# A change to a kernel

A Trainium2 kernel in raw Bass. Each change is traced through the code before it is run; then its result is given, and at the end why.

## The inputs

From the reference program:

~~~python
kernel_name = 'mk_prb_d1_jaxref_r8_5b982f'
~~~

The reference program's inputs, by name, type and shape:

~~~text
L0_attn_x: float32 [2, 512, 512]
L0_attn_wq_w: float32 [512, 512]
L0_attn_wq_b: float32 [512]
L0_attn_wk_w: float32 [16, 512]
L0_attn_wk_b: float32 [16]
L0_attn_wv_w: float32 [16, 512]
L0_attn_wv_b: float32 [16]
L0_attn_wo_w: float32 [512, 512]
L0_attn_wo_b: float32 [512]
L0_ffn_w_gate: float32 [8, 170, 64]
L0_ffn_w_up: float32 [8, 170, 64]
L0_ffn_w_down: float32 [8, 64, 170]
~~~

## The kernel

This version passes the check below. Parts that the changes do not touch are left out, as marked.

~~~python
import numpy as np
import concourse.bass as bass
from concourse import mybir
from contextlib import ExitStack
FP32 = mybir.dt.float32
BF16 = mybir.dt.bfloat16
FP16 = mybir.dt.float16
ALU = mybir.AluOpType
ACT = mybir.ActivationFunctionType
AX = mybir.AxisListType
P = 128
B, T, D = 2, 512, 512
TOK = B * T
NT = TOK // P
TT = T // P
DC = D // P
H, HD = 32, 16
VW = 2 * HD
J, OD, HID = 8, D // 8, 170
F = J * HID
MF = -(-F // P)
FL = F - (MF - 1) * P
GH = 4
NG = B * H // GH
GB = NG // B
GW = GH * T
NB = T // 32
PAIRS = [(0, 0), (0, 1), (0, 2), (1, 0), (1, 1), (2, 0)]
BANDS = len(PAIRS) * HD
ROWS = BANDS + 2
KV = BANDS + HD
QSLOTS = 2
Q_BANK = 2
TAIL = 5
SLOTS = 4
BLOCKS = [(kc, t) for kc in range(TT) for t in range(kc, TT)]
NBLK = len(BLOCKS)
WIDTH = [(TT - kc) * P for kc in range(TT)]
START = [GH * sum(WIDTH[:kc]) for kc in range(TT)]
PW = GH * sum(WIDTH)
DIAG = [s for s, (kc, t) in enumerate(BLOCKS) if kc == t]
UNITS = [(1, (0, 1, 2, 3), 2), (0, (0, 1, 2, 3), 4), (2, (0, 1), 1), (2, (2, 3), 1), (3, (0, 1), 1), (3, (2, 3), 1)]
NU = len(UNITS)
UNIT_AT = {0: 0, 2: 1, 3: 2, 5: 3, 7: 4, 9: 5}
DOWN_BANK = 7
EARLY = 2
MDT_AT = {6: (0, 3), 7: (3, 6), 8: (6, 9), 9: (9, MF)}
ROWS_AT = {10 + NU * g + n: (g, n) for g in range(EARLY) for n in range(NU)}
MAXIMA_EARLY = {18: 0}
BY_ACT = (2, 3)
BUILT = [0, DC, 2 * DC - len(BY_ACT), 3 * DC - 2 * len(BY_ACT)]
EXPANDED_AT = {2: (0, 0), 3: (0, 1), 4: (1, 0), 5: (1, 1)}
DOWN_EVEN = [{4: (0, 1), 5: (1, 2), 6: (2, 3), 8: (3, 4), 9: (4, 5)},
             {1: (5, 6), 2: (6, 7), 4: (7, 8), 5: (8, 9), 6: (9, 10), 7: (10, MF)}]
DOWN_ODD = [{0: (0, 1), 1: (1, 2), 2: (2, 3), 4: (3, 4), 5: (4, 5), 6: (5, 6), 8: (6, 7), 9: (7, 8)},
            {0: (8, 9), 1: (9, 10), 2: (10, MF)}]
DOWN_STEPS = 3 * NT // 2
DOWN_ADDED = {3 * j + a: (2 * j + b - 1, n) for j in range(NT // 2) for a, b, n in ((1, 1, 4), (3, 2, 2))}
MAXIMA_AT = 2
SUMS_AT = 3
SUMS_BANK = 6
OUT_BANK = 7
OUT_AT = {k: [(s, k - DOWN_STEPS, c) for c, s in enumerate((4, 6, 8)) if k - DOWN_STEPS < TT]
             + [(1, k - DOWN_STEPS - 1, DC - 1) for _ in range(k > DOWN_STEPS)] for k in range(DOWN_STEPS, NG + 1)}
LATE_AT = {NG - 2: [(4, 4, 0), (5, 4, 1), (6, 5, 0), (7, 5, 1), (8, 6, 0), (9, 6, 1)],
           NG - 1: [(0, 7, 0), (2, 7, 1), (5, 4, 2), (7, 5, 2)],
           NG: [(0, 6, 2), (2, 7, 2)]}
TILE_SETS = (slice(0, 2), slice(2, TT), slice(TT, NT))
EPS = 1e-5
WARM_UPS = 19
XS = 1024.0
HS = 0.125
MASKED = -1e30
def build(nc, x, wqT, wkvT, woT, bq, bkv, bo, wg, wu, wd, signs, bands, out):
    ctx = ExitStack()
    with ctx:
        def sb(name, shape, dt=FP32):
            return ctx.enter_context(nc.sbuf_tensor(name, shape, dt))
        def sem(name):
            return ctx.enter_context(nc.semaphore(name))
        x_sb = sb("x_sb", [P, NT, D])
        early = sb("early", [P, 2 * TT * D + F])
# ... lines 83 to 86 left out
        xnT = sb("xnT", [P, DC, TOK])
        attnT = xnT
        mdT = sb("mdT", [P, MF, D], FP16)
        xhl = sb("xhl", [P, 2, DC, TOK], FP16)
        xhi, xlo = xhl[:, 0], xhl[:, 1]
        wkv_sb = sb("wkv_sb", [P, DC, KV])
        wo_sb = sb("wo_sb", [P, DC, D])
        bq_sb = sb("bq_sb", [P, DC])
        bkv_sb = sb("bkv_sb", [KV, 1])
        bo_sb = sb("bo_sb", [P, D])
        signs_sb = sb("signs_sb", [P, 2, DC, J])
        bands_sb = sb("bands_sb", [BANDS, 2])
        raw = sb("raw", [P, max(3 * F, SLOTS * GW // 2)])
        qstack = raw[0:ROWS, 0:SLOTS * GW // 2].bitcast(BF16)
        mgu = sb("mgu", [P, 2, DC, F], FP16)
# ... lines 102 to 105 left out
        zeros = hbuf[:, 0, 0, 0:T]
        ends = [hbuf[:, w, TAIL:MF].rearrange("p m t -> p (m t)") for w in range(2)]
        rest_words = ends[0].bitcast(FP32)
        qrest = [rest_words[:, u * T:(u + 1) * T] for u in range(6)] + [xn[:, u, :] for u in range(2)]
        qlow = ends[1].bitcast(BF16)[:, 0:4 * T].rearrange("p (s r t) -> p s r t", s=QSLOTS, r=2)
        qhigh = ends[1].bitcast(BF16)[:, 4 * T:12 * T].rearrange("p (u t) -> p u t", u=B * DC)
        kvf = early[0:KV, 2 * D:2 * D + TOK]
        kfirst = early[0:BANDS, TT * D:TT * D + TOK // 2].bitcast(BF16)
        krest = early[0:BANDS, TT * D + TOK // 2:TT * D + TOK // 2 + TOK]
        kcast = early[0:BANDS, TT * D + 3 * TOK // 2:TT * D + 2 * TOK].bitcast(BF16)
        kstack = sb("kstack", [ROWS, TOK], BF16)
        v_sb = sb("v_sb", [P, NT, VW])
        sig = sb("sig", [P, 2, T])
# ... lines 119 to 134 left out
        identf = sb("identf", [P, P])
# ... lines 136 to 138 left out
        negm = sb("negm", [P, 2, GH, TT])
        mparts = sb("mparts", [P, 2, 2, GH * TT], BF16)
        mrows = sb("mrows", [2 * GH * TT, 2, P], BF16)
        rden = sb("rden", [P, 2, NB])
        ps = ctx.enter_context(nc.psum_tensor("ps", [P, 8, 512], FP32))
        q_dram = nc.dram_tensor("q_parts", [3, D, TOK], BF16, kind="Internal").ap()
        m_dram = nc.dram_tensor("minus_maxima", [NG, 2 * GH * TT, P], BF16, kind="Internal").ap()
        x_ld = [sem(f"x_ld{i}") for i in range(NT // 2)]
        wq_ld, wkv_ld, wo_ld, small_ld = sem("wq_ld"), sem("wkv_ld"), sem("wo_ld"), sem("small_ld")
        raw_ld = [sem(f"raw_ld{i}") for i in range(3)]
        filled, consts, zeros_ready = sem("filled"), sem("consts"), sem("zeros_ready")
        stats_done, mv_done, vare_ready, rstd_ready = sem("stats_done"), sem("mv_done"), sem("vare_ready"), sem("rstd_ready")
        xn_ready, xt_ready, xnT_ready, xhi_ready, xlo_ready = (sem("xn_ready"), sem("xt_ready"), sem("xnT_ready"),
                                                               sem("xhi_ready"), sem("xlo_ready"))
        xb_ready = sem("xb_ready")
        q_ready, q1_ready, qr_ready, q2_ready, q3_ready = (sem("q_ready"), sem("q1_ready"), sem("qr_ready"), sem("q2_ready"),
                                                           sem("q3_ready"))
        q_out = [sem(f"q_out{i}") for i in range(B * DC)]
        k_ready, kf_ready, k1_ready, kr_ready, kc_ready, kstack_ready = (
            sem("k_ready"), sem("kf_ready"), sem("k1_ready"), sem("kr_ready"), sem("kc_ready"), sem("kstack_ready"))
        v_ready, vsb_ready = sem("v_ready"), sem("vsb_ready")
        wsum_ready, wsum_act, total_ready, schain, scales_ready = (sem("wsum_ready"), sem("wsum_act"), sem("total_ready"),
                                                                   sem("schain"), sem("scales_ready"))
        neg_done, tern_done, built, built_act = sem("neg_done"), sem("tern_done"), sem("built"), sem("built_act")
        thr_ready, bo_ld = sem("thr_ready"), sem("bo_ld")
        gate_ready, up_ready, sig_ready, gated_ready = sem("gate_ready"), sem("up_ready"), sem("sig_ready"), sem("gated_ready")
        hid_ready, hhi_ready, hlo_ready = sem("hid_ready"), sem("hhi_ready"), sem("hlo_ready")
# ... lines 166 to 177 left out
        def _(sp):
            x_t = x.rearrange("(n p) d -> p n d", p=P)
            def load_x(i):
                sp.dma_start(x_sb[:, 2 * i:2 * i + 2, :], x_t[:, 2 * i:2 * i + 2, :]).then_inc(x_ld[i], 16)
            def load_raw(i, w):
                sp.dma_start(raw[:, i * F:(i + 1) * F], w).then_inc(raw_ld[i], 16)
            def store_high(u):
                b, m = u // DC, u % DC
                sp.wait_ge(q1_ready, u + 1)
                sp.dma_start(q_dram[0, m * P:(m + 1) * P, b * T:(b + 1) * T], qhigh[:, u, :]).then_inc(q_out[u], 16)
            def store_low(u):
                b, m = u // DC, u % DC
                sp.wait_ge(q2_ready, u + 1)
                sp.wait_ge(q3_ready, u + 1)
                sp.dma_start(q_dram[1:3, m * P:(m + 1) * P, b * T:(b + 1) * T].rearrange("r p t -> p r t"),
                             qlow[:, u % QSLOTS]).then_inc(q_out[u], 16)
            load_x(0)
            load_x(1)
            load_x(2)
            load_x(3)
            sp.dma_start(wq_sb[:], wqT.rearrange("(c p) n -> p c n", p=P)).then_inc(wq_ld, 16)
            load_raw(0, wg)
            load_raw(1, wu)
            load_raw(2, wd)
            sp.dma_start(wo_sb[:], woT.rearrange("(c p) n -> p c n", p=P)).then_inc(wo_ld, 16)
            for u in range(B * DC):
                store_high(u)
            def load_stack(g):
                sp.wait_ge(q_out[g // 2], 32)
                for r, (part, _) in enumerate(PAIRS):
                    sp.dma_start(
                        qstack[r * HD:(r + 1) * HD, (g % SLOTS) * GW:(g % SLOTS + 1) * GW].rearrange("d (h t) -> d h t", h=GH),
                        q_dram[part, (g % GB) * GH * HD:(g % GB + 1) * GH * HD, (g // GB) * T:(g // GB + 1) * T]
                        .rearrange("(h d) t -> d h t", d=HD)).then_inc(stack_ld[g % 2], 16)
            def load_maxima(g):
                sp.wait_ge(mt_read, g + 1)
                sp.dma_start(m_dram[g], mrows[:, g % 2, :]).then_inc(mrow_st[g % 2], 16)
                sp.wait_ge(mrow_st[g % 2], 16 * (g // 2 + 1))
                sp.dma_start(qstack[BANDS:ROWS, (g % SLOTS) * GW:(g % SLOTS + 1) * GW],
                             m_dram[g].rearrange("(r s) q -> r (s q)", r=2)).then_inc(mrow_ld[g % 2], 16)
            out_t = out.rearrange("(n p) d -> p n d", p=P)
            def store(t):
                sp.wait_ge(y_ready, t + 1)
                sp.dma_start(out_t[:, t, :], x_sb[:, t, :]).then_inc(y_out, 16)
            store_low(0)
            store_low(1)
            sp.wait_ge(wsum_ready, 2)
            sp.wait_ge(wsum_act, 1)
            sp.wait_ge(tern_done, 3)
            load_stack(0)
            load_stack(1)
            store_low(2)
            sp.wait_ge(stack_ld[0], 16 * len(PAIRS))
            load_stack(2)
            store_low(3)
            sp.wait_ge(stack_ld[1], 16 * len(PAIRS))
            load_stack(3)
            for u in range(4, B * DC):
                store_low(u)
            load_maxima(0)
            for k in range(NG + 1):
                if SLOTS <= k + 3 < NG:
                    sp.wait_ge(cols_ready, NBLK * k)
                    load_stack(k + 3)
                if k + 1 < NG:
# ... lines 243 to 263 left out
            def rsqrt(t):
                pool.wait_ge(vare_ready, t.stop)
                nc.gpsimd.tensor_tensor(rstd[:, t], vare[:, t], half[:, t], ALU.pow).then_inc(rstd_ready, t.stop - t.start)
            def q_third(u):
                pool.wait_ge(qr_ready, u + 1)
                pool.wait_ge(q2_ready, u + 1)
                nc.gpsimd.tensor_tensor(qlow[:, u % QSLOTS, 1, :], qrest[u], qlow[:, u % QSLOTS, 0, :],
                                        ALU.subtract).then_inc(q3_ready, 1)
# ... lines 272 to 274 left out
            def hidden_low(m, b, rows):
                n = 2 * m + b
                pool.wait_ge(hid_ready, n + 1)
                pool.wait_ge(hhi_ready, n + 1)
                cols = slice(b * T, (b + 1) * T)
                nc.gpsimd.tensor_tensor(hbuf[0:rows, 1, m, cols], hid[0:rows, b, :],
                                        hbuf[0:rows, 0, m, cols], ALU.subtract).then_inc(hlo_ready, 1)
# ... lines 282 to 292 left out
            def zero_above(g, s):
                kc = BLOCKS[s][0]
                corner = (probs[g % 2][:, START[kc]:START[kc] + GH * WIDTH[kc]]
                          .rearrange("p (h w) -> p h w", h=GH)[:, :, 0:P])
                pool.wait_ge(exp_ready, NBLK * g + s + 1)
                nc.gpsimd.affine_select(out=corner, in_=corner, compare_op=ALU.is_ge, fill=0.0, base=0,
                                        pattern=[[0, GH], [1, P]], channel_multiplier=-1).then_inc(sel_ready, 1)
            def divide(g):
                pool.wait_ge(rden_ready, g + 1)
                if g >= 4:
                    pool.wait_ge(attnT_ready, g // 2 - 1)
                src = turned[:, g % 2, :].rearrange("p (n r) -> p n r", n=NB)[:, :, 0:HD]
                dst = means[:, g // 2 % 2, :].rearrange("p (n r) -> p n r", n=NB)[:, :, g % 2 * HD:(g % 2 + 1) * HD]
                nc.gpsimd.tensor_tensor(dst, src, rden[:, g % 2, :].unsqueeze(2).to_broadcast([P, NB, HD]),
                                        ALU.mult).then_inc(mean_ready, 1)
# ... lines 308 to 317 left out
        def _(act):
            act.dma_start(bq_sb[:], bq).then_inc(small_ld, 16)
            act.dma_start(bkv_sb[:], bkv).then_inc(small_ld, 16)
            act.dma_start(signs_sb[:].rearrange("p a c k -> p (a c k)"), signs).then_inc(small_ld, 16)
            act.dma_start(bands_sb[:], bands).then_inc(small_ld, 16)
            act.dma_start(wkv_sb[:], wkvT.rearrange("(c p) n -> p c n", p=P)).then_inc(wkv_ld, 16)
            act.dma_start(bo_sb[:], bo.rearrange("(a n) -> a n", a=1).to_broadcast([P, D])).then_inc(bo_ld, 16)
            def q_first(u):
                act.wait_ge(q_ready, u + 1)
                nc.scalar.activation(qhigh[:, u, :], ps[:, Q_BANK + u % DC, :], ACT.Identity,
                                     bias=bq_sb[:, u % DC:u % DC + 1]).then_inc(q1_ready, 1)
            def q_second(u):
                act.wait_ge(qr_ready, u + 1)
                if u >= QSLOTS:
                    act.wait_ge(q_out[u - QSLOTS], 32)
                nc.scalar.activation(qlow[:, u % QSLOTS, 0, :], qrest[u], ACT.Copy).then_inc(q2_ready, 1)
            def kv_full(b):
                act.wait_ge(k_ready, b + 1)
                nc.scalar.activation(kvf[:, b * T:(b + 1) * T], ps[0:KV, 6 + b, :], ACT.Identity,
                                     bias=bkv_sb[:, 0:1]).then_inc(kf_ready, 1)
            def k_first():
                act.wait_ge(kf_ready, B)
                nc.scalar.activation(kfirst, kvf[0:BANDS], ACT.Copy).then_inc(k1_ready, 1)
            def k_cast():
                act.wait_ge(kr_ready, 1)
                nc.scalar.activation(kcast, krest, ACT.Copy).then_inc(kc_ready, 1)
            def turned_x(n):
                act.wait_ge(xt_ready, n + 1)
                src = ps[:, n % 2, :].rearrange("p (c q) -> p c q", c=DC)
                nc.scalar.activation(xnT[:, :, n * P:(n + 1) * P], src, ACT.Copy).then_inc(xnT_ready, 1)
            def x_high(b):
                t = slice(b * T, (b + 1) * T)
                act.wait_ge(xnT_ready, (b + 1) * TT)
                for c in range(DC):
                    nc.scalar.activation(xhi[:, c, t], xnT[:, c, t], ACT.Copy, scale=XS).then_inc(xhi_ready, 1)
            def down_sum():
                act.wait_ge(raw_ld[2], 16)
                nc.scalar.activation(md[:, 0, :], raw[:, 2 * F:3 * F], ACT.Abs, accum_out=wsum[:, 2:3]).then_inc(wsum_act, 1)
            def expand(c, kind, dst, ks):
                for k in ks:
                    j = (2 * c) ^ k
                    last = nc.scalar.activation(dst[:, c, k * HID:(k + 1) * HID], tern[:, j * HID:(j + 1) * HID], ACT.Copy,
                                                scale=signs_sb[:, kind, c, k:k + 1])
                if ks[-1] == J - 1:
                    last.then_inc(built_act, 1)
            def expand_down(n):
                if n in EXPANDED_AT:
                    c, part = EXPANDED_AT[n]
                    act.wait_ge(tern_done, 3)
                    expand(BY_ACT[c], 1, md, range(part * J // 2, (part + 1) * J // 2))
            for n in range(TT):
                turned_x(n)
            x_high(0)
            act.wait_ge(small_ld, 16 * 4)
            q_first(0)
            q_first(1)
# ... lines 374 to 378 left out
            x_high(1)
            for u in range(4, B * DC):
                q_first(u)
            act.wait_ge(tern_done, 2)
            for c in BY_ACT:
                expand(c, 0, mu, range(J))
            for b in range(B):
                kv_full(b)
            def sigmoid(m, b, rows):
                n = 2 * m + b
                act.wait_ge(gate_ready, n + 1)
                nc.scalar.activation(sig[0:rows, b, :], ps[0:rows, 2 * b, :], ACT.Sigmoid,
                                     scale=gscale[0:rows, 0:1]).then_inc(sig_ready, 1)
            def hidden_high(m, b, rows):
                n = 2 * m + b
                cols = slice(b * T, (b + 1) * T)
                act.wait_ge(hid_ready, n + 1)
                nc.scalar.activation(hbuf[0:rows, 0, m, cols], hid[0:rows, b, :],
                                     ACT.Copy).then_inc(hhi_ready, 1)
            act.wait_ge(scales_ready, 1)
            sigmoid(0, 0, P)
            q_second(0)
            k_first()
            hidden_high(0, 0, P)
            sigmoid(0, 1, P)
            q_second(1)
            k_cast()
            hidden_high(0, 1, P)
            def copy_down(m):
                rows = P if m < MF - 1 else FL
                act.wait_ge(mdt_ready, m + 1)
                nc.scalar.activation(mdT[0:rows, m, :], ps[0:rows, 4 + m % 4, 0:D // 2].bitcast(FP16),
                                     ACT.Copy).then_inc(mdT_ready[0], 1)
            for m in range(1, MF):
                if m == TAIL:
                    act.wait_ge(q3_ready, B * DC)
                for b in range(B):
                    rows = P if m < MF - 1 else FL
                    sigmoid(m, b, rows)
                    if B * m + b < B * DC:
                        q_second(B * m + b)
                    expand_down(B * m + b)
                    hidden_high(m, b, rows)
                    for a in range(*MDT_AT.get(B * m + b, (0, 0))):
                        if a % 2 == 0:
                            copy_down(a)
            def exponent(g, s):
                kc, t = BLOCKS[s]
                dst = (probs[g % 2][:, START[kc]:START[kc] + GH * WIDTH[kc]]
                       .rearrange("p (h w) -> p h w", h=GH)[:, :, (t - kc) * P:(t - kc + 1) * P])
                act.wait_ge(cols_ready, NBLK * g + s + 1)
                if s == 0 and g >= 2:
                    act.wait_ge(pv_ready, g - 1)
                nc.scalar.activation(dst, ps[:, 4 + s % 2, :].rearrange("p (h q) -> p h q", h=GH), ACT.Exp,
                                     scale=float(HD) ** -0.5).then_inc(exp_ready, 1)
            act.wait_ge(built, BUILT[3])
            act.wait_ge(up_ready, 2 * MF)
            for k in range(NG):
                for s in range(NBLK):
                    exponent(k, s)
        @block.vector
        def _(dve):
            def statistics(t):
                for n in range(t.start, t.stop):
                    dve.wait_ge(x_ld[n // 2], 16)
                    nc.vector.bn_stats(stats[:, n, :], x_sb[:, n, :]).then_inc(stats_done, 1)
                for n in range(t.start, t.stop):
                    dve.wait_ge(stats_done, n + 1)
                    nc.vector.bn_aggr(mv[:, n, :], stats[:, n, :]).then_inc(mv_done, 1)
                dve.wait_ge(mv_done, t.stop)
                nc.vector.tensor_scalar(vare[:, t], mv[:, t, 1], EPS, None, ALU.add).then_inc(vare_ready, t.stop - t.start)
            def normalise(t):
                dve.wait_ge(rstd_ready, t.stop)
                for n in range(t.start, t.stop):
                    if n >= TT:
                        dve.wait_ge(xt_ready, n - TT + 1)
                    nc.vector.tensor_scalar(xn[:, n % TT, :], x_sb[:, n, :], mv[:, n, 0:1], rstd[:, n:n + 1],
                                            ALU.subtract, ALU.mult).then_inc(xn_ready, 1)
            def x_low(b):
                dve.wait_ge(xnT_ready, (b + 1) * TT)
                dve.wait_ge(xhi_ready, (b + 1) * DC)
                t = slice(b * T, (b + 1) * T)
                for c in range(DC):
                    last = nc.vector.scalar_tensor_tensor(out=xlo[:, c, t], in0=xnT[:, c, t], scalar=XS,
                                                          in1=xhi[:, c, t], op0=ALU.mult, op1=ALU.subtract)
                last.then_inc(xlo_ready, 1)
            def q_rest(u):
                dve.wait_ge(q1_ready, u + 1)
                nc.vector.scalar_tensor_tensor(out=qrest[u], in0=ps[:, Q_BANK + u % DC, :], scalar=bq_sb[:, u % DC:u % DC + 1],
                                               in1=qhigh[:, u, :], op0=ALU.add, op1=ALU.subtract).then_inc(qr_ready, 1)
            def k_rest():
                dve.wait_ge(k1_ready, 1)
                nc.vector.scalar_tensor_tensor(out=krest, in0=kfirst, scalar=bands_sb[:, 0:1], in1=kvf[0:BANDS],
                                               op0=ALU.mult, op1=ALU.add).then_inc(kr_ready, 1)
            def k_stack():
                dve.wait_ge(kc_ready, 1)
                nc.vector.scalar_tensor_tensor(out=kstack[0:BANDS, :], in0=kcast, scalar=bands_sb[:, 1:2], in1=krest,
                                               op0=ALU.mult, op1=ALU.add).then_inc(kstack_ready, 1)
            def v_copy(b):
                dve.wait_ge(v_ready, b + 1)
                nc.vector.tensor_copy(v_sb[:, b * TT:(b + 1) * TT, 0:HD],
                                      ps[:, 4, b * TT * HD:(b + 1) * TT * HD].rearrange("p (t d) -> p t d", t=TT)).then_inc(vsb_ready, 1)
            def negatives(w):
                if w:
                    dve.wait_ge(built, BUILT[w])
                if w == 2:
                    dve.wait_ge(built_act, len(BY_ACT))
                nc.vector.tensor_scalar(neg[:], raw[:, w * F:(w + 1) * F], nthr[:, w:w + 1], None,
                                        ALU.is_lt).then_inc(neg_done, 1)
            def ternary(w):
                dve.wait_ge(neg_done, w + 1)
                nc.vector.scalar_tensor_tensor(out=tern[:], in0=raw[:, w * F:(w + 1) * F], scalar=thr[:, w:w + 1], in1=neg[:],
                                               op0=ALU.is_gt, op1=ALU.subtract).then_inc(tern_done, 1)
                dve.wait_ge(tern_done, w + 1)
            def expand(c, kind, dst, ks=range(J)):
                for k in ks:
                    j = (2 * c) ^ k
                    last = nc.vector.tensor_scalar(dst[:, c, k * HID:(k + 1) * HID], tern[:, j * HID:(j + 1) * HID],
                                                   signs_sb[:, kind, c, k:k + 1], None, ALU.mult)
                if ks[-1] == J - 1:
                    last.then_inc(built, 1)
            nc.vector.memset(zeros, 0.0).then_inc(zeros_ready, 1)
            statistics(TILE_SETS[0])
# ... lines 502 to 504 left out
            def raw_sum(w):
                dve.wait_ge(raw_ld[w], 16)
                nc.vector.tensor_reduce(wsum[:, w:w + 1], raw[:, w * F:(w + 1) * F], axis=AX.X, op=ALU.add,
                                        apply_absolute_value=True).then_inc(wsum_ready, 1)
            def thresholds(w, bank, col):
                nc.vector.tensor_scalar(nthr[:, w], ps[:, bank, col], -0.5 / (2 * F * OD), None, ALU.mult).then_inc(thr_ready, 1)
                nc.vector.tensor_scalar(thr[:, w], ps[:, bank, col], 0.5 / (2 * F * OD), None, ALU.mult).then_inc(thr_ready, 1)
            def scales():
                nc.vector.tensor_scalar(gscale[:], thr[:, 0:1], 2.0 / XS, None, ALU.mult).then_inc(schain, 1)
                nc.vector.tensor_scalar(fprod[:], thr[:, 0:1], thr[:, 1:2], 8.0 / HS, ALU.mult, ALU.mult).then_inc(schain, 1)
                dve.wait_ge(schain, 2)
                nc.vector.tensor_scalar(fscale[:], fprod[:], thr[:, 2:3], None, ALU.mult).then_inc(scales_ready, 1)
            statistics(TILE_SETS[2])
            normalise(TILE_SETS[2])
            raw_sum(0)
            raw_sum(1)
            dve.wait_ge(small_ld, 16 * 4)
            q_rest(0)
            dve.wait_ge(total_ready, 1)
            thresholds(slice(0, 2), 7, slice(0, 2))
            dve.wait_ge(thr_ready, 2)
            negatives(0)
            ternary(0)
            q_rest(1)
            expand(0, 0, mg)
            expand(1, 0, mg)
            q_rest(2)
            expand(2, 0, mg)
# ... lines 533 to 548 left out
            q_rest(7)
            def hidden(m, b, rows, first=False):
                n = 2 * m + b
                dve.wait_ge(sig_ready, n + 1)
                nc.vector.scalar_tensor_tensor(out=gated[0:rows, b, :], in0=ps[0:rows, 2 * b, :], scalar=HS / (XS * XS),
                                               in1=sig[0:rows, b, :], op0=ALU.mult, op1=ALU.mult).then_inc(gated_ready, 1)
                dve.wait_ge(gated_ready, n + 1)
                dve.wait_ge(up_ready, n + 1)
                if not first:
                    dve.wait_ge(hlo_ready, n - 1)
                nc.vector.tensor_tensor(hid[0:rows, b, :], ps[0:rows, 2 * b + 1, :], gated[0:rows, b, :],
                                        ALU.mult).then_inc(hid_ready, 1)
            hidden(0, 0, P, first=True)
            k_rest()
            negatives(2)
            hidden(0, 1, P, first=True)
            ternary(2)
            def copy_down(m):
                dve.wait_ge(mdt_ready, m + 1)
                nc.vector.tensor_copy(mdT[:, m, :], ps[:, 4 + m % 4, 0:D // 2].bitcast(FP16)).then_inc(mdT_ready[1], 1)
            def add_down(tile):
                dve.wait_ge(down_ready, tile + 1)
                row = x_sb[:, tile, :]
                nc.vector.scalar_tensor_tensor(out=row, in0=ps[:, DOWN_BANK, :], scalar=fscale[:, 0:1], in1=row,
                                               op0=ALU.mult, op1=ALU.add).then_inc(down_used, 1)
            def add_output(t):
                dve.wait_ge(o_ready, t + 1)
                bank = OUT_BANK if t < TT else t - TT
                nc.vector.tensor_tensor(x_sb[:, t, :], ps[:, bank, :], x_sb[:, t, :], ALU.add).then_inc(y_ready, 1)
            def maxima(g, n):
                t, heads, per = UNITS[n]
                keys = (t + 1) * P
                bank = 4 * (g < EARLY) + 2 * (n % 2)
                banks = slice(bank, bank + len(heads) // per)
                dve.wait_ge(rows_ready, NU * g + n + 1)
                if t < 2:
                    src = ps[:, banks, 0:per * keys].rearrange("p b (h k) -> p (b h) k", h=per)
                else:
                    src = ps[:, banks, 0:keys]
                nc.vector.tensor_reduce(negm[:, g % 2, heads[0]:heads[-1] + 1, t], src, axis=AX.X, op=ALU.max,
                                        negate=True).then_inc(rows_used, 1)
            def split_maxima(g):
                dve.wait_ge(rows_used, NU * (g + 1))
                if g >= 2:
                    dve.wait_ge(mt_ready, g - 1)
                flat = negm[:, g % 2].rearrange("p h t -> p (h t)")
                nc.vector.tensor_copy(mparts[:, g % 2, 0, :], flat).then_inc(m1_ready, 1)
                dve.wait_ge(m1_ready, g + 1)
                nc.vector.tensor_tensor(mparts[:, g % 2, 1, :], flat, mparts[:, g % 2, 0, :],
                                        ALU.subtract).then_inc(mparts_ready, 1)
            def copy_maxima(g):
                dve.wait_ge(mt_ready, g + 1)
                if g >= 2:
                    dve.wait_ge(mrow_st[g % 2], 16 * (g // 2))
                nc.vector.tensor_copy(mrows[:, g % 2, :], ps[0:2 * GH * TT, 4 * (g + 1 < EARLY) + 3, 0:P // 2].bitcast(BF16)).then_inc(mt_read, 1)
            def turn_sums(g):
                dve.wait_ge(pv_ready, g + 1)
                if g >= 2:
                    dve.wait_ge(mean_ready, g - 1)
                nc.vector.transpose(turned[:, g % 2, :], ps[:, SUMS_BANK, :]).then_inc(turned_ready, 1)
                dve.wait_ge(turned_ready, g + 1)
                nc.vector.reciprocal(rden[:, g % 2, :],
                                     turned[:, g % 2, :].rearrange("p (n r) -> p n r", n=NB)[:, :, HD]).then_inc(rden_ready, 1)
            def turn_means(u):
                dve.wait_ge(mean_ready, 2 * u + 2)
                nc.vector.transpose(attnT[:, u % DC, u // DC * T:(u // DC + 1) * T], means[:, u % 2, :]).then_inc(attnT_ready, 1)
            for m in range(1, MF):
                for b in range(B):
                    hidden(m, b, P if m < MF - 1 else FL)
                    if B * m + b == 2:
                        for a in range(B):
                            v_copy(a)
                    if B * m + b == 3:
                        k_stack()
                    if B * m + b in EXPANDED_AT:
                        c, part = EXPANDED_AT[B * m + b]
                        expand(c, 1, md, range(part * J // 2, (part + 1) * J // 2))
                    for a in range(*MDT_AT.get(B * m + b, (0, 0))):
                        if a % 2:
# ... lines 628 to 631 left out
                        if n == NU - 1:
                            split_maxima(g)
                    if B * m + b in MAXIMA_EARLY:
                        copy_maxima(MAXIMA_EARLY[B * m + b])
            dve.wait_ge(xb_ready, NT)
            dve.wait_ge(q_ready, B * DC)
            dve.wait_ge(k_ready, B)
            dve.wait_ge(xhi_ready, B * DC)
            for k in range(NG + 1):
                for n in range(NU):
                    if k + EARLY < NG:
                        maxima(k + EARLY, n)
                    if n == 1 and k + 1 < NG:
# ... lines 645 to 658 left out
        def _(pe):
# ... lines 660 to 663 left out
            def transposes(n):
                pe.wait_ge(xn_ready, n + 1)
                if n >= 2:
                    pe.wait_ge(xnT_ready, n - 1)
                for c in range(DC):
                    last = nc.tensor.transpose(ps[:, n % 2, c * P:(c + 1) * P], xn[:, n % TT, c * P:(c + 1) * P], identf[:])
                last.then_inc(xt_ready, 1)
            def project_q(u):
                b, m = u // DC, u % DC
                if b:
                    pe.wait_ge(q1_ready, m + 1)
                    pe.wait_ge(qr_ready, m + 1)
                for c in range(DC):
                    last = nc.tensor.matmul(ps[:, Q_BANK + m, :], wq_sb[:, c, m * P:(m + 1) * P], xnT[:, c, b * T:(b + 1) * T],
                                            start=c == 0, stop=c == DC - 1)
                last.then_inc(q_ready, 1)
            def project_kv(b):
                for c in range(DC):
                    last = nc.tensor.matmul(ps[0:KV, 6 + b, :], wkv_sb[:, c, :], xnT[:, c, b * T:(b + 1) * T],
                                            start=c == 0, stop=c == DC - 1)
                last.then_inc(k_ready, 1)
            def transpose_v(b):
                for i in range(TT):
                    at = b * TT + i
                    last = nc.tensor.transpose(ps[:, 4, at * HD:(at + 1) * HD], kvf[BANDS:KV, at * P:(at + 1) * P],
                                               identf[BANDS:KV, BANDS:KV])
                last.then_inc(v_ready, 1)
            for n in range(TT):
                transposes(n)
            pe.wait_ge(xnT_ready, TT)
            pe.wait_ge(wq_ld, 16)
            project_q(0)
            project_q(1)
            pe.wait_ge(wsum_ready, 2)
            nc.tensor.matmul(ps[:, 7, 0:2], ones[:], wsum[:, 0:2], start=True, stop=True).then_inc(total_ready, 1)
            project_q(2)
            for n in range(TT, NT):
                transposes(n)
            project_q(3)
            pe.wait_ge(xnT_ready, NT)
            project_q(4)
            pe.wait_ge(wsum_act, 1)
            nc.tensor.matmul(ps[:, 0, 0:1], ones[:], wsum[:, 2:3], start=True, stop=True).then_inc(total_ready, 1)
            for u in range(5, B * DC):
                project_q(u)
            pe.wait_ge(wkv_ld, 16)
            pe.wait_ge(thr_ready, 2)
            for b in range(B):
                project_kv(b)
            def hidden(m, b, rows, first=False):
                n = 2 * m + b
                t = slice(b * T, (b + 1) * T)
                if first:
                    pe.wait_ge(xlo_ready, b + 1)
                    if b:
                        pe.wait_ge(q1_ready, DC + 2)
                        pe.wait_ge(qr_ready, DC + 2)
                    else:
                        pe.wait_ge(thr_ready, 4)
                else:
                    pe.wait_ge(hid_ready, n - 1)
                for w, bank, ready in ((mg, 2 * b, gate_ready), (mu, 2 * b + 1, up_ready)):
                    if first:
                        pe.wait_ge(built, BUILT[bank % 2 + 1])
                        if bank % 2:
                            pe.wait_ge(built_act, len(BY_ACT))
                    for c in range(DC):
                        for h, xh in enumerate((xhi, xlo)):
                            last = nc.tensor.matmul(ps[0:rows, bank, :], w[:, c, m * P:m * P + rows], xh[:, c, t],
                                                    start=c == 0 and h == 0, stop=c == DC - 1 and h == 1)
                    last.then_inc(ready, 1)
            def transpose_down(m):
                rows = P if m < MF - 1 else FL
                if m == 0:
                    pe.wait_ge(built, BUILT[3])
                    pe.wait_ge(built_act, 2 * len(BY_ACT))
                    pe.wait_ge(q1_ready, B * DC)
                    pe.wait_ge(qr_ready, B * DC)
                    pe.wait_ge(kf_ready, B)
                    pe.wait_ge(vsb_ready, B)
                if m >= 4:
                    pe.wait_ge(mdT_ready[m % 2], (m - 4) // 2 + 1)
                for c in range(DC):
                    last = nc.tensor.transpose(ps[0:rows, 4 + m % 4, c * P // 2:(c + 1) * P // 2].bitcast(FP16),
                                               md[:, c, m * P:m * P + rows], ident16[:])
                last.then_inc(mdt_ready, 1)
            def down(tile, first, end):
                if first == 0 and tile:
# ... lines 752 to 761 left out
                if end == MF:
                    last.then_inc(down_ready, 1)
            def scores_by_row(g, n):
                if g == 0 and n == 0:
# ... lines 766 to 789 left out
            def turn_maxima(g):
                pe.wait_ge(mparts_ready, g + 1)
                if g == NG - 1:
                    pe.wait_ge(rows_used, NU * NG)
                nc.tensor.transpose(ps[0:2 * GH * TT, 4 * (g + 1 < EARLY) + 3, 0:P // 2].bitcast(BF16),
                                    mparts[:, g % 2].rearrange("p a s -> p (a s)"), identb[:]).then_inc(mt_ready, 1)
            def scores_by_column(g, s):
                kc, t = BLOCKS[s]
                if g == 0 and s == 0:
                    pe.wait_ge(rows_used, NU * EARLY - 1)
                if s == 0:
                    pe.wait_ge(mrow_ld[g % 2], 16 * (g // 2 + 1))
                if g or s >= 2:
                    pe.wait_ge(exp_ready, NBLK * g + s - 1)
                at_k = (g // GB) * T + kc * P
                qs = qstack[:, (g % SLOTS) * GW:(g % SLOTS + 1) * GW].rearrange("r (h q) -> r h q", h=GH)
                nc.tensor.matmul(ps[:, 4 + s % 2, :].rearrange("p (h q) -> p h q", h=GH), kstack[:, at_k:at_k + P],
                                 qs[:, :, t * P:(t + 1) * P], start=True, stop=True).then_inc(cols_ready, 1)
            def weighted_sums(g):
                pe.wait_ge(exp_ready, NBLK * (g + 1))
                pe.wait_ge(sel_ready, len(DIAG) * (g + 1))
                if g:
                    pe.wait_ge(turned_ready, g)
                for kc in range(TT):
                    for h in range(GH):
                        at = START[kc] + h * WIDTH[kc]
                        last = nc.tensor.matmul(ps[h * VW:(h + 1) * VW, SUMS_BANK, kc * P:T], v_sb[:, g // GB * TT + kc, :],
                                                probs[g % 2][:, at:at + WIDTH[kc]], start=kc == 0, stop=kc == TT - 1,
                                                skip_group_check=True)
                last.then_inc(pv_ready, 1)
            def project_out(t, c):
                bank = OUT_BANK if t < TT else t - TT
                if c == 0:
                    pe.wait_ge(wo_ld, 16)
                    if t == 0:
                        pe.wait_ge(down_used, NT)
                    elif t < TT:
                        pe.wait_ge(y_ready, t)
# ... lines 828 to 831 left out
                last = nc.tensor.matmul(ps[:, bank, :], attnT[:, c, t * P:(t + 1) * P], wo_sb[:, c, :],
                                        start=c == 0, stop=c == DC - 1, skip_group_check=True)
                if c == DC - 1:
                    last.then_inc(o_ready, 1)
            for b in range(B):
                hidden(0, b, P, first=True)
            pe.wait_ge(kf_ready, B)
            pe.wait_ge(q1_ready, DC + 3)
            pe.wait_ge(qr_ready, DC + 3)
            for b in range(B):
                transpose_v(b)
            for m in range(1, MF):
                for b in range(B):
                    hidden(m, b, P if m < MF - 1 else FL)
                    for a in range(*MDT_AT.get(B * m + b, (0, 0))):
                        transpose_down(a)
                    if B * m + b in ROWS_AT:
# ... lines 849 to 873 left out
def octonion_signs():
    s = np.zeros((J, J, J), np.float32)
    s[0, 0, 0] = 1.0
    for i in range(1, J):
        s[0, i, i] = s[i, 0, i] = 1.0
        s[i, i, 0] = -1.0
    for a, b, c in [(1, 2, 3), (1, 4, 5), (1, 7, 6), (2, 4, 6), (2, 5, 7), (3, 4, 7), (3, 6, 5)]:
        for p, q, r in ((a, b, c), (b, c, a), (c, a, b)):
            s[p, q, r], s[q, p, r] = 1.0, -1.0
    return s
def slots(w, component_last):
    w = w.transpose(0, 2, 1) if component_last else w
    halves = [w[[j ^ h for j in range(J)]].transpose(1, 0, 2).reshape(OD, F) for h in range(2)]
    return np.ascontiguousarray(np.concatenate(halves, 0))
def kernel(**inputs):
# ... lines 889 to 900 left out
    bands = np.zeros((BANDS, 2), np.float32)
    for r, (_, part) in enumerate(PAIRS):
        bands[r * HD:(r + 1) * HD, 0:part] = -1.0
    arrays = {
        "x": a["attn_x"].reshape(TOK, D),
        "wqT": a["attn_wq_w"].T,
        "wkvT": np.concatenate([a["attn_wk_w"].T] * len(PAIRS) + [a["attn_wv_w"].T], 1),
        "woT": a["attn_wo_w"].T.reshape(DC, 2, GH, HD, D).transpose(0, 2, 1, 3, 4).reshape(D, D),
        "bq": a["attn_wq_b"].reshape(DC, P).T,
        "bkv": np.concatenate([a["attn_wk_b"]] * len(PAIRS) + [a["attn_wv_b"]]).reshape(KV, 1),
        "bo": a["attn_wo_b"],
        "wg": slots(a["ffn_w_gate"], True),
        "wu": slots(a["ffn_w_up"], True),
        "wd": slots(a["ffn_w_down"], False),
        "signs": signs.reshape(P, 2 * DC * J),
        "bands": bands,
# ... lines 917 to 919 left out
    args = [nc.dram_tensor(k, v.shape, mybir.dt.from_np(v.dtype), kind="ExternalInput").ap() for k, v in arrays.items()]
    out = nc.dram_tensor("out", (TOK, D), FP32, kind="ExternalOutput").ap()
# ... lines 922 to 925 left out
~~~

## The check

Each version is built for the chip and then run in the instruction-level simulator with its race detector on. The run must end, and the outputs must be finite and agree with the reference within bounds. A version can fail by a data race, a semaphore race, a deadlock, NaN or inf, wrong values, a read of memory that it has not written, or a refusal by the build. The simulator fills memory that was never written with NaN and refuses most reads of bytes that still belong to an earlier tile. The race detector takes semaphore waits and drains, with what follows from them, as order. Queue order serves between TensorE's matmuls and transposes, except in the row-tile case below; on another engine it does not order a compute instruction's write after an earlier compute instruction's read, whatever the distance. It also counts as data races, when nothing orders them, two engines on one PSUM bank and 32-partition quadrant, reads included; two matmuls from different row tiles of one tiling mode into one bank and quadrant; and two Pool instructions in which different Q7 cores both read or both write the same 16 partitions, the cores being counted from each operand's start partition. A wait on an engine's compute instruction covers its earlier compute instructions. Most reads of SBUF or PSUM bytes last written under another tensor's name are refused, padding included.

## Change 1, to the kernel above

~~~diff
--- before.py
+++ after.py
@@ -28,7 +28,9 @@
 PAIRS = [(0, 0), (0, 1), (0, 2), (1, 0), (1, 1), (2, 0)]
 BANDS = len(PAIRS) * HD
 ROWS = BANDS + 2
-KV = BANDS + HD
+KV = 2 * HD
+KT = P // KV
+KN = TOK // KT
 QSLOTS = 2
 Q_BANK = 2
 TAIL = 5
@@ -92,7 +94,7 @@
         wkv_sb = sb("wkv_sb", [P, DC, KV])
         wo_sb = sb("wo_sb", [P, DC, D])
         bq_sb = sb("bq_sb", [P, DC])
-        bkv_sb = sb("bkv_sb", [KV, 1])
+        bkv_sb = sb("bkv_sb", [P, 1])
         bo_sb = sb("bo_sb", [P, D])
         signs_sb = sb("signs_sb", [P, 2, DC, J])
         bands_sb = sb("bands_sb", [BANDS, 2])
@@ -109,7 +111,8 @@
         qrest = [rest_words[:, u * T:(u + 1) * T] for u in range(6)] + [xn[:, u, :] for u in range(2)]
         qlow = ends[1].bitcast(BF16)[:, 0:4 * T].rearrange("p (s r t) -> p s r t", s=QSLOTS, r=2)
         qhigh = ends[1].bitcast(BF16)[:, 4 * T:12 * T].rearrange("p (u t) -> p u t", u=B * DC)
-        kvf = early[0:KV, 2 * D:2 * D + TOK]
+        kvt = sb("kvt", [P, KN])
+        kfull = early[0:BANDS, 2 * D:2 * D + TOK]
         kfirst = early[0:BANDS, TT * D:TT * D + TOK // 2].bitcast(BF16)
         krest = early[0:BANDS, TT * D + TOK // 2:TT * D + TOK // 2 + TOK]
         kcast = early[0:BANDS, TT * D + 3 * TOK // 2:TT * D + 2 * TOK].bitcast(BF16)
@@ -142,6 +145,7 @@
         rden = sb("rden", [P, 2, NB])
         ps = ctx.enter_context(nc.psum_tensor("ps", [P, 8, 512], FP32))
         q_dram = nc.dram_tensor("q_parts", [3, D, TOK], BF16, kind="Internal").ap()
+        kv_dram = nc.dram_tensor("keys_values", [P, KN], FP32, kind="Internal").ap()
         m_dram = nc.dram_tensor("minus_maxima", [NG, 2 * GH * TT, P], BF16, kind="Internal").ap()
         x_ld = [sem(f"x_ld{i}") for i in range(NT // 2)]
         wq_ld, wkv_ld, wo_ld, small_ld = sem("wq_ld"), sem("wkv_ld"), sem("wo_ld"), sem("small_ld")
@@ -156,7 +160,7 @@
         q_out = [sem(f"q_out{i}") for i in range(B * DC)]
         k_ready, kf_ready, k1_ready, kr_ready, kc_ready, kstack_ready = (
             sem("k_ready"), sem("kf_ready"), sem("k1_ready"), sem("kr_ready"), sem("kc_ready"), sem("kstack_ready"))
-        v_ready, vsb_ready = sem("v_ready"), sem("vsb_ready")
+        v_ready, vsb_ready, kv_st, kfull_ld = sem("v_ready"), sem("vsb_ready"), sem("kv_st"), sem("kfull_ld")
         wsum_ready, wsum_act, total_ready, schain, scales_ready = (sem("wsum_ready"), sem("wsum_act"), sem("total_ready"),
                                                                    sem("schain"), sem("scales_ready"))
         neg_done, tern_done, built, built_act = sem("neg_done"), sem("tern_done"), sem("built"), sem("built_act")
@@ -193,11 +197,11 @@
                              qlow[:, u % QSLOTS]).then_inc(q_out[u], 16)
             load_x(0)
             load_x(1)
-            load_x(2)
-            load_x(3)
             sp.dma_start(wq_sb[:], wqT.rearrange("(c p) n -> p c n", p=P)).then_inc(wq_ld, 16)
             load_raw(0, wg)
             load_raw(1, wu)
+            load_x(2)
+            load_x(3)
             load_raw(2, wd)
             sp.dma_start(wo_sb[:], woT.rearrange("(c p) n -> p c n", p=P)).then_inc(wo_ld, 16)
             for u in range(B * DC):
@@ -219,6 +223,13 @@
             def store(t):
                 sp.wait_ge(y_ready, t + 1)
                 sp.dma_start(out_t[:, t, :], x_sb[:, t, :]).then_inc(y_out, 16)
+            sp.wait_ge(kf_ready, 1)
+            sp.dma_start(kv_dram, kvt[:]).then_inc(kv_st, 16)
+            sp.wait_ge(kv_st, 16)
+            sp.wait_ge(xt_ready, NT)
+            for r in range(len(PAIRS)):
+                sp.dma_start(kfull[r * HD:(r + 1) * HD, :].rearrange("e (j t) -> e j t", j=KT),
+                             kv_dram.rearrange("(j e) t -> e j t", j=KT)[0:HD]).then_inc(kfull_ld, 16)
             store_low(0)
             store_low(1)
             sp.wait_ge(wsum_ready, 2)
@@ -331,13 +342,13 @@
                 if u >= QSLOTS:
                     act.wait_ge(q_out[u - QSLOTS], 32)
                 nc.scalar.activation(qlow[:, u % QSLOTS, 0, :], qrest[u], ACT.Copy).then_inc(q2_ready, 1)
-            def kv_full(b):
-                act.wait_ge(k_ready, b + 1)
-                nc.scalar.activation(kvf[:, b * T:(b + 1) * T], ps[0:KV, 6 + b, :], ACT.Identity,
-                                     bias=bkv_sb[:, 0:1]).then_inc(kf_ready, 1)
+            def kv_full():
+                act.wait_ge(k_ready, 1)
+                nc.scalar.activation(kvt[:], ps[:, 6, 0:KN], ACT.Identity, bias=bkv_sb[:, 0:1]).then_inc(kf_ready, 1)
             def k_first():
-                act.wait_ge(kf_ready, B)
-                nc.scalar.activation(kfirst, kvf[0:BANDS], ACT.Copy).then_inc(k1_ready, 1)
+                act.wait_ge(kfull_ld, 16 * len(PAIRS))
+                act.wait_ge(q_ready, B * DC)
+                nc.scalar.activation(kfirst, kfull, ACT.Copy).then_inc(k1_ready, 1)
             def k_cast():
                 act.wait_ge(kr_ready, 1)
                 nc.scalar.activation(kcast, krest, ACT.Copy).then_inc(kc_ready, 1)
@@ -382,8 +393,7 @@
             act.wait_ge(tern_done, 2)
             for c in BY_ACT:
                 expand(c, 0, mu, range(J))
-            for b in range(B):
-                kv_full(b)
+            kv_full()
             def sigmoid(m, b, rows):
                 n = 2 * m + b
                 act.wait_ge(gate_ready, n + 1)
@@ -398,12 +408,11 @@
             act.wait_ge(scales_ready, 1)
             sigmoid(0, 0, P)
             q_second(0)
-            k_first()
             hidden_high(0, 0, P)
             sigmoid(0, 1, P)
             q_second(1)
-            k_cast()
             hidden_high(0, 1, P)
+            k_first()
             def copy_down(m):
                 rows = P if m < MF - 1 else FL
                 act.wait_ge(mdt_ready, m + 1)
@@ -417,6 +426,8 @@
                     sigmoid(m, b, rows)
                     if B * m + b < B * DC:
                         q_second(B * m + b)
+                    if B * m + b == 4:
+                        k_cast()
                     expand_down(B * m + b)
                     hidden_high(m, b, rows)
                     for a in range(*MDT_AT.get(B * m + b, (0, 0))):
@@ -468,16 +479,15 @@
                                                in1=qhigh[:, u, :], op0=ALU.add, op1=ALU.subtract).then_inc(qr_ready, 1)
             def k_rest():
                 dve.wait_ge(k1_ready, 1)
-                nc.vector.scalar_tensor_tensor(out=krest, in0=kfirst, scalar=bands_sb[:, 0:1], in1=kvf[0:BANDS],
+                nc.vector.scalar_tensor_tensor(out=krest, in0=kfirst, scalar=bands_sb[:, 0:1], in1=kfull,
                                                op0=ALU.mult, op1=ALU.add).then_inc(kr_ready, 1)
             def k_stack():
                 dve.wait_ge(kc_ready, 1)
                 nc.vector.scalar_tensor_tensor(out=kstack[0:BANDS, :], in0=kcast, scalar=bands_sb[:, 1:2], in1=krest,
                                                op0=ALU.mult, op1=ALU.add).then_inc(kstack_ready, 1)
-            def v_copy(b):
-                dve.wait_ge(v_ready, b + 1)
-                nc.vector.tensor_copy(v_sb[:, b * TT:(b + 1) * TT, 0:HD],
-                                      ps[:, 4, b * TT * HD:(b + 1) * TT * HD].rearrange("p (t d) -> p t d", t=TT)).then_inc(vsb_ready, 1)
+            def v_copy():
+                dve.wait_ge(v_ready, 1)
+                nc.vector.tensor_copy(v_sb[:, :, 0:HD], ps[:, 4, 0:NT * KV].rearrange("p (t e) -> p t e", t=NT)[:, :, HD:KV]).then_inc(vsb_ready, 1)
             def negatives(w):
                 if w:
                     dve.wait_ge(built, BUILT[w])
@@ -514,15 +524,15 @@
                 nc.vector.tensor_scalar(fprod[:], thr[:, 0:1], thr[:, 1:2], 8.0 / HS, ALU.mult, ALU.mult).then_inc(schain, 1)
                 dve.wait_ge(schain, 2)
                 nc.vector.tensor_scalar(fscale[:], fprod[:], thr[:, 2:3], None, ALU.mult).then_inc(scales_ready, 1)
-            statistics(TILE_SETS[2])
-            normalise(TILE_SETS[2])
             raw_sum(0)
             raw_sum(1)
             dve.wait_ge(small_ld, 16 * 4)
             q_rest(0)
+            statistics(TILE_SETS[2])
             dve.wait_ge(total_ready, 1)
             thresholds(slice(0, 2), 7, slice(0, 2))
             dve.wait_ge(thr_ready, 2)
+            normalise(TILE_SETS[2])
             negatives(0)
             ternary(0)
             q_rest(1)
@@ -559,7 +569,6 @@
                 nc.vector.tensor_tensor(hid[0:rows, b, :], ps[0:rows, 2 * b + 1, :], gated[0:rows, b, :],
                                         ALU.mult).then_inc(hid_ready, 1)
             hidden(0, 0, P, first=True)
-            k_rest()
             negatives(2)
             hidden(0, 1, P, first=True)
             ternary(2)
@@ -616,9 +625,9 @@
                 for b in range(B):
                     hidden(m, b, P if m < MF - 1 else FL)
                     if B * m + b == 2:
-                        for a in range(B):
-                            v_copy(a)
-                    if B * m + b == 3:
+                        v_copy()
+                        k_rest()
+                    if B * m + b == 5:
                         k_stack()
                     if B * m + b in EXPANDED_AT:
                         c, part = EXPANDED_AT[B * m + b]
@@ -635,7 +644,7 @@
                         copy_maxima(MAXIMA_EARLY[B * m + b])
             dve.wait_ge(xb_ready, NT)
             dve.wait_ge(q_ready, B * DC)
-            dve.wait_ge(k_ready, B)
+            dve.wait_ge(k_ready, 1)
             dve.wait_ge(xhi_ready, B * DC)
             for k in range(NG + 1):
                 for n in range(NU):
@@ -677,16 +686,17 @@
                     last = nc.tensor.matmul(ps[:, Q_BANK + m, :], wq_sb[:, c, m * P:(m + 1) * P], xnT[:, c, b * T:(b + 1) * T],
                                             start=c == 0, stop=c == DC - 1)
                 last.then_inc(q_ready, 1)
-            def project_kv(b):
+            def project_kv():
                 for c in range(DC):
-                    last = nc.tensor.matmul(ps[0:KV, 6 + b, :], wkv_sb[:, c, :], xnT[:, c, b * T:(b + 1) * T],
-                                            start=c == 0, stop=c == DC - 1)
+                    for j in range(KT):
+                        last = nc.tensor.matmul(ps[j * KV:(j + 1) * KV, 6, 0:KN], wkv_sb[:, c, :], xnT[:, c, j * KN:(j + 1) * KN],
+                                                start=c == 0, stop=c == DC - 1)
                 last.then_inc(k_ready, 1)
-            def transpose_v(b):
-                for i in range(TT):
-                    at = b * TT + i
-                    last = nc.tensor.transpose(ps[:, 4, at * HD:(at + 1) * HD], kvf[BANDS:KV, at * P:(at + 1) * P],
-                                               identf[BANDS:KV, BANDS:KV])
+            def transpose_v():
+                for t in range(NT):
+                    j, at = t * P // KN, t * P % KN
+                    rows = slice(j * KV, (j + 1) * KV)
+                    last = nc.tensor.transpose(ps[:, 4, t * KV:(t + 1) * KV], kvt[rows, at:at + P], identf[rows, rows])
                 last.then_inc(v_ready, 1)
             for n in range(TT):
                 transposes(n)
@@ -708,8 +718,7 @@
                 project_q(u)
             pe.wait_ge(wkv_ld, 16)
             pe.wait_ge(thr_ready, 2)
-            for b in range(B):
-                project_kv(b)
+            project_kv()
             def hidden(m, b, rows, first=False):
                 n = 2 * m + b
                 t = slice(b * T, (b + 1) * T)
@@ -739,8 +748,7 @@
                     pe.wait_ge(built_act, 2 * len(BY_ACT))
                     pe.wait_ge(q1_ready, B * DC)
                     pe.wait_ge(qr_ready, B * DC)
-                    pe.wait_ge(kf_ready, B)
-                    pe.wait_ge(vsb_ready, B)
+                    pe.wait_ge(vsb_ready, 1)
                 if m >= 4:
                     pe.wait_ge(mdT_ready[m % 2], (m - 4) // 2 + 1)
                 for c in range(DC):
@@ -835,11 +843,10 @@
                     last.then_inc(o_ready, 1)
             for b in range(B):
                 hidden(0, b, P, first=True)
-            pe.wait_ge(kf_ready, B)
+            pe.wait_ge(kf_ready, 1)
             pe.wait_ge(q1_ready, DC + 3)
             pe.wait_ge(qr_ready, DC + 3)
-            for b in range(B):
-                transpose_v(b)
+            transpose_v()
             for m in range(1, MF):
                 for b in range(B):
                     hidden(m, b, P if m < MF - 1 else FL)
@@ -904,10 +911,10 @@
     arrays = {
         "x": a["attn_x"].reshape(TOK, D),
         "wqT": a["attn_wq_w"].T,
-        "wkvT": np.concatenate([a["attn_wk_w"].T] * len(PAIRS) + [a["attn_wv_w"].T], 1),
+        "wkvT": np.concatenate([a["attn_wk_w"].T, a["attn_wv_w"].T], 1),
         "woT": a["attn_wo_w"].T.reshape(DC, 2, GH, HD, D).transpose(0, 2, 1, 3, 4).reshape(D, D),
         "bq": a["attn_wq_b"].reshape(DC, P).T,
-        "bkv": np.concatenate([a["attn_wk_b"]] * len(PAIRS) + [a["attn_wv_b"]]).reshape(KV, 1),
+        "bkv": np.concatenate([a["attn_wk_b"], a["attn_wv_b"]] * KT).reshape(P, 1),
         "bo": a["attn_wo_b"],
         "wg": slots(a["ffn_w_gate"], True),
         "wu": slots(a["ffn_w_up"], True),
~~~

### Trace

1. Hunks, in order.
- Constants: KV goes from 112 to 32; KT = 128/32 = 4 and KN = 1024/4 = 256 are new.
- `bkv_sb` becomes [P,1]. `kvt` [P,256] is new, and `kfull` = early[0:96, 1024:2048] replaces `kvf`.
- `kv_dram` [128,256] and semaphores `kv_st`, `kfull_ld` are new.
- SP: `load_x(2)` and `load_x(3)` go after wg and wu; one store and six loads build `kfull`.
- ACT: one `kv_full`; `k_first` and `k_cast` move later.
- DVE: `k_rest` moves to n=2 and `k_stack` to n=5; there is one `v_copy`; statistics and normalise of the last set move after `raw_sum`.
- PE: `project_kv` writes bank 6 in four partition blocks; `transpose_v` reads `kvt` in four partition blocks and writes bank 4; waits are adjusted.
- Host: `wkvT` has 32 columns and `bkv` has 128 rows.

2. `project_kv`: does interleaving four groups in bank 6 lose partial sums? For c=0, j=0..3 write `ps[j*KV:(j+1)*KV, 6, 0:KN]`, which is partitions 0-31, 32-63, 64-95 and 96-127, each with start. The Trainium skill's PSUM page clears has_written per bank and written quadrant, so each start touches only its own group. K is 128 for every matmul, so these are column tiles of one row span. Output start partitions 0/32/64/96 are legal. The wait `pe.wait_ge(thr_ready, 2)` remains. This closes.

3. `kv_full`: `act.wait_ge(k_ready, 1)` covers all sixteen matmuls, since the increment sits on the last one and matmuls complete in order. Bias [128,1] repeats k,v four times, matching row j*32+e. `kvt` is fully written, 128 x 256. This closes.

4. The DRAM trip: `sp.wait_ge(kf_ready, 1)`, then the store, then `sp.wait_ge(kv_st, 16)`, then six loads. For r, the source is rows j*32+e with e below 16, and the destination is partition r*16+e at columns j*256+t. Token j*256+t is right. The count 16*6 = 96 matches `act.wait_ge(kfull_ld, 16 * len(PAIRS))`. The destination partition stays in dim 0.

5. Does `kfull` overwrite live bytes of `early`? Columns 1024 to 2047 lie below TT*D = 2048. If they are xn slots 2 and 3 (that view is left out), their last readers are the transposes of tiles 6 and 7, and `sp.wait_ge(xt_ready, NT)` covers them. `kfirst` starts at 2048, where wq may lie, and `act.wait_ge(q_ready, B * DC)` guards it. `krest` follows through k1_ready, and `kcast` through kr_ready. This closes on the printed lines.

6. Can the new SP waits deadlock? SP stands at kf_ready before `store_low(0)`. ACT reaches `kv_full` after x_high(1), q_first(4..7) and the mu expansions, none of which needs a low store. `q_second(0)` and `q_second(1)` do not wait on q_out. `k_first` comes after `hidden_high(0, 1)` and needs the loads and q_ready 8, for which `q_first(7)` has already waited. `q_second(2)` needs q_out[0] = 32, given by store_high(0) and store_low(0), which SP issues after the kfull loads. DVE at n=2 waits v_ready and k1_ready; PE gives v_ready before hidden(1,0). `k_cast` at n=4 waits kr_ready, which DVE gives at n=2; `k_stack` at n=5 waits kc_ready. No cycle appears.

7. The DVE reorder: `q_rest(0)` needs q1_ready 1, from ACT after the first four tiles. total_ready 1 needs raw_sum(0) and raw_sum(1) and project_q(0) and project_q(1), which use xnT of the first half only. PE issues transposes(4) after that matmul and waits for xn_ready 5 from the later normalise. Each x tile is still awaited through `x_ld[n // 2]`. The rstd step on Pool is partly left out, though `rsqrt` waits vare_ready. No cycle appears.

8. `transpose_v`: trips are t=0: j=0, at=0, rows 0:32; t=1: j=0, at=128; t=2: j=1, at=0, rows 32:64; t=4: rows 64:96; t=7: j=3, at=128, rows 96:128. The identity slice starts on the same partitions, so the operands are legal. The output `ps[:, 4, t * KV:(t + 1) * KV]` spans all 128 partitions, in columns 0-31, 32-63 and so on up to 224-255 of bank 4.

9. Are transposes on different rows ordered? The contraction is now 32 rows from partition 32j, so t=1 runs on row tile 0 and t=2 on row tile 32, in one mode of 32 rows by 128 columns. Both write bank 4 in all four quadrants. The loop has no wait, and only `last.then_inc(v_ready, 1)` follows it. The Trainium skill's PSUM page says different row tiles may not access one bank at the same time, and that two TensorE writes of that kind raise a collision. Disjoint columns do not help. The check gives queue order between TensorE instructions except across row tiles.

10. Did the earlier code have this form? It read `kvf[BANDS:KV]`, partitions 96-111, in every trip: one row tile, so the exception did not apply. The new tile move happens at t=1 to 2, 3 to 4 and 5 to 6, on every schedule.

11. The preceding waits on kf_ready 1, q1_ready 7 and qr_ready 7 guard bank 4 against its ACT and DVE readers of project_q(6), and `kvt`'s writer. None of them comes between two transposes. The suspicion stands.

12. `v_copy`: [:, :, HD:KV] of 8 blocks of 32 takes the v columns 16 to 31 into v_sb[:, :, 0:16], after v_ready. Bank 6 before transpose_down(2): PE already waited kf_ready 1, so dropping that wait is covered. vsb_ready 1 guards bank 4.

13. Weighing: buffer reuse, counts and layouts close. The one fault is the unordered pair of transposes from different row tiles into bank 4, certain on every schedule. The forecast is a data race reported as a PSUM bank conflict.

Verdict before the run: it fails with a data race (chance of passing: 6 in 100).

### Result

The version failed with a data race.

~~~text
PsumBankConflict: PSUM bank conflict (core 0): PE WRITE(ps) and the earlier PE WRITE(ps) both use PSUM bank 4, partitions 0-31, and nothing orders them: the earlier instruction is PE instruction #135 and engine PE is only synchronized with PE instructions through #101. PSUM collision: two Tensor Engine matmuls from different row tiles (stationary operands at SBUF partitions 0 and 32, tiling mode 32x128) write the same PSUM bank quadrant (partitions 0-127 and 0-127) without ordering. The PE array runs different row tiles of one tiling mode concurrently; on trn2 this is NRT error 1004 (PSUM_COLLISION) at 4 or more fp32 columns per matmul and silently wrong sums at 1-2 columns.
Prior Instruction I-2141 :  PE Matmult out=[dt.float32@ps_set+2080:[[4096, 128], [1, 32]]] in=[dt.float32@identf_set:[[128, 32], [1, 32]], dt.float32@kvt_set+128:[[256, 32], [1, 128]]] start_tensor_calc=True stop_tensor_calc=True is_transpose=True tile_size=(32, 128) tile_position=(0, 0) 
Current Instruction I-2142 :  PE Matmult out=[dt.float32@ps_set+2112:[[4096, 128], [1, 32]]] in=[dt.float32@identf_set+4128:[[128, 32], [1, 32]], dt.float32@kvt_set+8192:[[256, 32], [1, 128]]] start_tensor_calc=True stop_tensor_calc=True is_transpose=True tile_size=(32, 128) tile_position=(32, 0) 
~~~

## Trying a fix

Step 9 found this fault. I-2141 is the trip t=1 (columns 32-63 of bank 4, row tile 0) and I-2142 is t=2 (columns 64-95, row tile 32). A repair must keep both off different row tiles; transposing all 128 rows of `kvt` at once does.

~~~diff
--- before.py
+++ after.py
@@ -488,5 +488,7 @@
             def v_copy():
                 dve.wait_ge(v_ready, 1)
-                nc.vector.tensor_copy(v_sb[:, :, 0:HD], ps[:, 4, 0:NT * KV].rearrange("p (t e) -> p t e", t=NT)[:, :, HD:KV]).then_inc(vsb_ready, 1)
+                src = ps[:, 4, 0:NT * KV].rearrange("p (i j e) -> p j i e", i=KN // P, j=KT)[:, :, :, HD:KV]
+                dst = v_sb[:, :, 0:HD].rearrange("p (j i) d -> p j i d", j=KT)
+                nc.vector.tensor_copy(dst, src).then_inc(vsb_ready, 1)
             def negatives(w):
                 if w:
@@ -694,8 +696,6 @@
                 last.then_inc(k_ready, 1)
             def transpose_v():
-                for t in range(NT):
-                    j, at = t * P // KN, t * P % KN
-                    rows = slice(j * KV, (j + 1) * KV)
-                    last = nc.tensor.transpose(ps[:, 4, t * KV:(t + 1) * KV], kvt[rows, at:at + P], identf[rows, rows])
+                for i in range(KN // P):
+                    last = nc.tensor.transpose(ps[:, 4, i * P:(i + 1) * P], kvt[:, i * P:(i + 1) * P], identf[:])
                 last.then_inc(v_ready, 1)
             for n in range(TT):
~~~

Both transposes now contract over 128 rows, so they share one row tile and queue order serves. Output column i*128 + j*32 + e holds token tile 2*j + i, and `v_copy` takes e from 16 to 31 into that tile, so values should agree. The signal and the waits stay. The new risks are the copy's three free dimensions and a second fault behind the first, perhaps in the reuse of `early`, part of which is left out. Chance of passing: 86 in 100.

The patched version passed the check.

The patched version passes in the simulator and was not run on a chip. The patch cures the fault: both transposes of `transpose_v` now use one row tile, where queue order serves. The try said that a repair must keep the two off different row tiles, which is too strict: a wait that orders each move to another row tile after the earlier transposes, or a PSUM bank of its own for each row tile, would also remove the fault. It adds no wait and keeps the rest of the change; what it gives up is only the eight transposes by 32-row blocks, whose different row tiles could run at once. The forecast's worry over `early` was a guess at left-out lines.

## Why change 1 failed

The deciding rule stands in the check, in the message and in the Trainium skill's PSUM page: different row tiles of one tiling mode may not write one bank and quadrant unordered. Disjoint columns do not help. Before the change every trip read the same start partition, so queue order served.

A chip would be harmed too: that page reports error 1004 at four or more fp32 columns per matmul, and these have 32. This kernel on a chip is not run.

The trace in hindsight. The forecast was right. Step 9 decided it and holds, with step 8 supplying the tiles; the pair reported is the first move that step 10 lists.

The patched version keeps the DRAM trip, the SP waits, the DVE reorder and the four column groups in bank 6, and it passes. That bears out steps 2, 4, 6 and 7 for the simulator only. Step 5 rested on a left-out view of `early`, and step 7 on a partly left-out Pool block. The pass shows no fault there, but does not show the left-out lines to be as supposed.

To carry over. When a change makes matmuls or transposes with operands of fewer than 128 rows run on different row tiles of one tiling mode, check whether any two of them write the same PSUM bank and quadrant with nothing but queue order between them; disjoint columns do not separate different row tiles.
